# RWKV stage: the mix of current value and running state moves from GpSimd to VectorE

A Trainium2 kernel in raw Bass, reviewed for correctness before it was run.

## The reference

~~~python
import numpy as np
import jax
import jax.numpy as jnp
def _softmax(x, axis=-1):
    return jax.nn.softmax(x, axis=axis)
def _gelu(x):
    return jax.nn.gelu(x, approximate=True)
def _silu(x):
    return jax.nn.silu(x)
def _sigmoid(x):
    return jax.nn.sigmoid(x)
def _layernorm(x, axis=-1, eps=1e-05):
    m = jnp.mean(x, axis=axis, keepdims=True)
    v = jnp.var(x, axis=axis, keepdims=True)
    return (x - m) / jnp.sqrt(v + eps)
def _scatter_add(tgt, idx, src, axis=0):
    return tgt.at[idx].add(src)
def _segment_sum(src, seg, n):
    return jax.ops.segment_sum(src, seg, n)
kernel_name = 'mk_macaron_d2_jaxref_r8_3f34ee'
def setup_inputs(seed: int=0):
    np.random.seed(seed)
    _w = jnp.asarray
    def _L0_attn_setup():
        import jax, jax.numpy as jnp
        import numpy as np
        D_MODEL = 128
        N_HEADS = 16
        N_KV_HEADS = 4
        HEAD_DIM = 64
        S = 4
        W = 32
        B = 2
        T = 256
        def _sink_mask(seq_len, sink, window):
            t = jnp.arange(seq_len)
            i = t[:, None]
            j = t[None, :]
            sink_band = j < min(sink, seq_len)
            window_band = j >= jnp.maximum(i - window + 1, 0)
            causal = j <= i
            return causal & (sink_band | window_band)
        key = jax.random.key(seed)
        ks = jax.random.split(key, 5)
        scale = 0.02
        X = jax.random.normal(ks[0], (B, T, D_MODEL), dtype=jnp.float32)
        Wq = jax.random.normal(ks[1], (D_MODEL, N_HEADS * HEAD_DIM), dtype=jnp.float32) * scale
        Wk = jax.random.normal(ks[2], (D_MODEL, N_KV_HEADS * HEAD_DIM), dtype=jnp.float32) * scale
        Wv = jax.random.normal(ks[3], (D_MODEL, N_KV_HEADS * HEAD_DIM), dtype=jnp.float32) * scale
        Wo = jax.random.normal(ks[4], (N_HEADS * HEAD_DIM, D_MODEL), dtype=jnp.float32) * scale
        return {'X': X, 'Wq': Wq, 'Wk': Wk, 'Wv': Wv, 'Wo': Wo}
    _L0_attn_in = _L0_attn_setup()
    def _L0_ffn_setup():
        import jax, jax.numpy as jnp
        import numpy as np
        NUM_EXPERTS = 8
        TOP_K = 2
        D_MODEL = 128
        D_HID = 512
        BATCH, SEQ = (2, 256)
        key = jax.random.key(seed)
        ks = jax.random.split(key, 5)
        s = 0.02
        return {'x': jax.random.normal(ks[0], (BATCH, SEQ, D_MODEL), dtype=jnp.float32), 'Wg': jax.random.normal(ks[1], (D_MODEL, NUM_EXPERTS), dtype=jnp.float32) * s, 'bg': jnp.zeros((NUM_EXPERTS,), dtype=jnp.float32), 'W0': jax.random.normal(ks[2], (NUM_EXPERTS, D_MODEL, D_HID), dtype=jnp.float32) * s, 'b0': jnp.zeros((NUM_EXPERTS, D_HID), dtype=jnp.float32), 'W1': jax.random.normal(ks[3], (NUM_EXPERTS, D_MODEL, D_HID), dtype=jnp.float32) * s, 'b1': jnp.zeros((NUM_EXPERTS, D_HID), dtype=jnp.float32), 'W2': jax.random.normal(ks[4], (NUM_EXPERTS, D_HID, D_MODEL), dtype=jnp.float32) * s, 'b2': jnp.zeros((NUM_EXPERTS, D_MODEL), dtype=jnp.float32)}
    _L0_ffn_in = _L0_ffn_setup()
    def _L1_attn_setup():
        import jax, jax.numpy as jnp
        import numpy as np
        B, T, C = (8, 512, 128)
        LN_EPS = 1e-05
        NEG_INF = -1e+38
        def _ln(x, g, b):
            mu = jnp.mean(x, axis=-1, keepdims=True)
            var = jnp.mean(jnp.square(x - mu), axis=-1, keepdims=True)
            return (x - mu) * jax.lax.rsqrt(var + LN_EPS) * g + b
        def _shift(x):
            return jnp.concatenate([jnp.zeros_like(x[:, :1]), x[:, :-1]], axis=1)
        def _wkv(w, u, k, v):
            kt = jnp.moveaxis(k, 1, 0)
            vt = jnp.moveaxis(v, 1, 0)
            aa = jnp.zeros(k.shape[::2], k.dtype)
            bb = jnp.zeros(k.shape[::2], k.dtype)
            pp = jnp.full(k.shape[::2], NEG_INF, k.dtype)
            def step(carry, kv):
                aa, bb, pp = carry
                kk, vv = kv
                p = jnp.maximum(pp, u + kk)
                e1 = jnp.exp(pp - p)
                e2 = jnp.exp(u + kk - p)
                y = (e1 * aa + e2 * vv) / (e1 + e2)
                p2 = jnp.maximum(pp + w, w + kk)
                e1u = jnp.exp(pp + w - p2)
                e2u = jnp.exp(w + kk - p2)
                aa = e1u * aa + e2u * vv
                bb = e1u + e2u
                pp = p2 + jnp.log(bb)
                return ((aa, bb, pp), y)
            _, ys = jax.lax.scan(step, (aa, bb, pp), (kt, vt))
            return jnp.moveaxis(ys, 0, 1)
        key = jax.random.key(seed)
        ks = jax.random.split(key, 20)
        n = lambda i, sh, s=1.0: jax.random.normal(ks[i], sh, jnp.float32) * s
        un = lambda i, sh: jax.random.uniform(ks[i], sh, jnp.float32)
        return {'x': n(0, (B, T, C)), 'w': n(1, (C,), 0.01), 'u': n(2, (C,), 0.01), 'rk': un(3, (C,)), 'rv': un(4, (C,)), 'rr': un(5, (C,)), 'crk': un(6, (C,)), 'crr': un(7, (C,)), 'Wk': n(8, (C, C), 0.02), 'Wv': n(9, (C, C), 0.02), 'Wr': n(10, (C, C), 0.02), 'Wck': n(11, (4 * C, C), 0.02), 'Wcv': n(12, (C, 4 * C), 0.02), 'Wcr': n(13, (C, C), 0.02), 'ln1_g': jnp.ones((C,)), 'ln1_b': jnp.zeros((C,)), 'ln2_g': jnp.ones((C,)), 'ln2_b': jnp.zeros((C,))}
    _L1_attn_in = _L1_attn_setup()
    def _L1_ffn_setup():
        import jax, jax.numpy as jnp
        import numpy as np
        B, S, D, E, H, DO = (4, 256, 128, 8, 512, 128)
        TOP_K = 2
        LN_EPS = 1e-05
        key = jax.random.key(seed)
        ks = jax.random.split(key, 9)
        s = 0.02
        return {'x': jax.random.normal(ks[0], (B, S, D), dtype=jnp.float32), 'W1': jax.random.normal(ks[1], (E, D, H), dtype=jnp.float32) * s, 'b1': jnp.zeros((E, H), dtype=jnp.float32), 'W2': jax.random.normal(ks[2], (E, H, DO), dtype=jnp.float32) * s, 'b2': jnp.zeros((E, DO), dtype=jnp.float32), 'gate_W': jax.random.normal(ks[3], (D, E), dtype=jnp.float32) * s, 'shared_W': jax.random.normal(ks[4], (D, DO), dtype=jnp.float32) * s, 'shared_b': jnp.zeros((DO,), dtype=jnp.float32), 'gamma': jnp.ones((DO,), dtype=jnp.float32), 'beta': jnp.zeros((DO,), dtype=jnp.float32)}
    _L1_ffn_in = _L1_ffn_setup()
    _d = {'L0_attn_X': _L0_attn_in['X'], 'L0_attn_Wq': _L0_attn_in['Wq'], 'L0_attn_Wk': _L0_attn_in['Wk'], 'L0_attn_Wv': _L0_attn_in['Wv'], 'L0_attn_Wo': _L0_attn_in['Wo'], 'L0_ffn_Wg': _L0_ffn_in['Wg'], 'L0_ffn_bg': _L0_ffn_in['bg'], 'L0_ffn_W0': _L0_ffn_in['W0'], 'L0_ffn_b0': _L0_ffn_in['b0'], 'L0_ffn_W1': _L0_ffn_in['W1'], 'L0_ffn_b1': _L0_ffn_in['b1'], 'L0_ffn_W2': _L0_ffn_in['W2'], 'L0_ffn_b2': _L0_ffn_in['b2'], 'L1_attn_w': _L1_attn_in['w'], 'L1_attn_u': _L1_attn_in['u'], 'L1_attn_rk': _L1_attn_in['rk'], 'L1_attn_rv': _L1_attn_in['rv'], 'L1_attn_rr': _L1_attn_in['rr'], 'L1_attn_crk': _L1_attn_in['crk'], 'L1_attn_crr': _L1_attn_in['crr'], 'L1_attn_Wk': _L1_attn_in['Wk'], 'L1_attn_Wv': _L1_attn_in['Wv'], 'L1_attn_Wr': _L1_attn_in['Wr'], 'L1_attn_Wck': _L1_attn_in['Wck'], 'L1_attn_Wcv': _L1_attn_in['Wcv'], 'L1_attn_Wcr': _L1_attn_in['Wcr'], 'L1_attn_ln1_g': _L1_attn_in['ln1_g'], 'L1_attn_ln1_b': _L1_attn_in['ln1_b'], 'L1_attn_ln2_g': _L1_attn_in['ln2_g'], 'L1_attn_ln2_b': _L1_attn_in['ln2_b'], 'L1_ffn_W1': _L1_ffn_in['W1'], 'L1_ffn_b1': _L1_ffn_in['b1'], 'L1_ffn_W2': _L1_ffn_in['W2'], 'L1_ffn_b2': _L1_ffn_in['b2'], 'L1_ffn_gate_W': _L1_ffn_in['gate_W'], 'L1_ffn_shared_W': _L1_ffn_in['shared_W'], 'L1_ffn_shared_b': _L1_ffn_in['shared_b'], 'L1_ffn_gamma': _L1_ffn_in['gamma'], 'L1_ffn_beta': _L1_ffn_in['beta']}
    _x0 = _d['L0_attn_X']
    _d['L0_attn_X'] = jax.random.normal(jax.random.fold_in(jax.random.key(seed), 1), (8, 256, 128), dtype=_x0.dtype)
    del _x0
    return _d
def reference(L0_attn_X, L0_attn_Wq, L0_attn_Wk, L0_attn_Wv, L0_attn_Wo, L0_ffn_Wg, L0_ffn_bg, L0_ffn_W0, L0_ffn_b0, L0_ffn_W1, L0_ffn_b1, L0_ffn_W2, L0_ffn_b2, L1_attn_w, L1_attn_u, L1_attn_rk, L1_attn_rv, L1_attn_rr, L1_attn_crk, L1_attn_crr, L1_attn_Wk, L1_attn_Wv, L1_attn_Wr, L1_attn_Wck, L1_attn_Wcv, L1_attn_Wcr, L1_attn_ln1_g, L1_attn_ln1_b, L1_attn_ln2_g, L1_attn_ln2_b, L1_ffn_W1, L1_ffn_b1, L1_ffn_W2, L1_ffn_b2, L1_ffn_gate_W, L1_ffn_shared_W, L1_ffn_shared_b, L1_ffn_gamma, L1_ffn_beta):
    def _L0_attn_ref(X, Wq, Wk, Wv, Wo):
        import jax, jax.numpy as jnp
        import numpy as np
        D_MODEL = 128
        N_HEADS = 16
        N_KV_HEADS = 4
        HEAD_DIM = 64
        S = 4
        W = 32
        B = 2
        T = 256
        def _sink_mask(seq_len, sink, window):
            t = jnp.arange(seq_len)
            i = t[:, None]
            j = t[None, :]
            sink_band = j < min(sink, seq_len)
            window_band = j >= jnp.maximum(i - window + 1, 0)
            causal = j <= i
            return causal & (sink_band | window_band)
        b, t, _ = X.shape
        d = HEAD_DIM
        Q = (X @ Wq).reshape(b, t, N_HEADS, d)
        K = (X @ Wk).reshape(b, t, N_KV_HEADS, d)
        V = (X @ Wv).reshape(b, t, N_KV_HEADS, d)
        rep = N_HEADS // N_KV_HEADS
        K = jnp.repeat(K, rep, axis=2)
        V = jnp.repeat(V, rep, axis=2)
        scale = 1.0 / np.sqrt(d)
        logits = jnp.einsum('bthd,bshd->bhts', Q * scale, K)
        M = _sink_mask(t, S, W)[None, None]
        neg = jnp.finfo(logits.dtype).min
        masked = jnp.where(M, logits, neg)
        mx = jnp.max(masked, axis=-1, keepdims=True)
        exp = jnp.exp(masked - mx) * M.astype(logits.dtype)
        denom = jnp.maximum(jnp.sum(exp, axis=-1, keepdims=True), jnp.finfo(logits.dtype).tiny)
        P = exp / denom
        Y = jnp.einsum('bhts,bshd->bthd', P, V)
        return Y.reshape(b, t, N_HEADS * d) @ Wo
    def _L0_ffn_ref(x, Wg, bg, W0, b0, W1, b1, W2, b2):
        import jax, jax.numpy as jnp
        import numpy as np
        NUM_EXPERTS = 8
        TOP_K = 2
        D_MODEL = 128
        D_HID = 512
        BATCH, SEQ = (2, 256)
        n, s, d = x.shape
        gate_logits = x @ Wg + bg
        top_vals, top_idx = jax.lax.top_k(gate_logits, TOP_K)
        w = jax.nn.softmax(top_vals, axis=-1)
        combine = jnp.sum(jax.nn.one_hot(top_idx, NUM_EXPERTS, dtype=x.dtype) * w[..., None], axis=-2)
        xf = x.reshape(n * s, d)
        h = jnp.einsum('td,edh->eth', xf, W0) + b0[:, None, :]
        g = jax.nn.silu(jnp.einsum('td,edh->eth', xf, W1) + b1[:, None, :])
        y = jnp.einsum('eth,ehd->etd', h * g, W2) + b2[:, None, :]
        out = jnp.einsum('te,etd->td', combine.reshape(n * s, NUM_EXPERTS), y)
        return out.reshape(n, s, d)
    def _L1_attn_ref(x, w, u, rk, rv, rr, crk, crr, Wk, Wv, Wr, Wck, Wcv, Wcr, ln1_g, ln1_b, ln2_g, ln2_b):
        import jax, jax.numpy as jnp
        import numpy as np
        B, T, C = (8, 512, 128)
        LN_EPS = 1e-05
        NEG_INF = -1e+38
        def _ln(x, g, b):
            mu = jnp.mean(x, axis=-1, keepdims=True)
            var = jnp.mean(jnp.square(x - mu), axis=-1, keepdims=True)
            return (x - mu) * jax.lax.rsqrt(var + LN_EPS) * g + b
        def _shift(x):
            return jnp.concatenate([jnp.zeros_like(x[:, :1]), x[:, :-1]], axis=1)
        def _wkv(w, u, k, v):
            kt = jnp.moveaxis(k, 1, 0)
            vt = jnp.moveaxis(v, 1, 0)
            aa = jnp.zeros(k.shape[::2], k.dtype)
            bb = jnp.zeros(k.shape[::2], k.dtype)
            pp = jnp.full(k.shape[::2], NEG_INF, k.dtype)
            def step(carry, kv):
                aa, bb, pp = carry
                kk, vv = kv
                p = jnp.maximum(pp, u + kk)
                e1 = jnp.exp(pp - p)
                e2 = jnp.exp(u + kk - p)
                y = (e1 * aa + e2 * vv) / (e1 + e2)
                p2 = jnp.maximum(pp + w, w + kk)
                e1u = jnp.exp(pp + w - p2)
                e2u = jnp.exp(w + kk - p2)
                aa = e1u * aa + e2u * vv
                bb = e1u + e2u
                pp = p2 + jnp.log(bb)
                return ((aa, bb, pp), y)
            _, ys = jax.lax.scan(step, (aa, bb, pp), (kt, vt))
            return jnp.moveaxis(ys, 0, 1)
        xa = _ln(x, ln1_g, ln1_b)
        xp = _shift(xa)
        xk = xa * rk + xp * (1.0 - rk)
        xv = xa * rv + xp * (1.0 - rv)
        xr = xa * rr + xp * (1.0 - rr)
        k = jnp.einsum('btc,dc->btd', xk, Wk)
        v = jnp.einsum('btc,dc->btd', xv, Wv)
        r = jnp.einsum('btc,dc->btd', xr, Wr)
        wkv = _wkv(w, u, k, v)
        x1 = x + jax.nn.sigmoid(r) * wkv
        xb = _ln(x1, ln2_g, ln2_b)
        xpb = _shift(xb)
        xck = xb * crk + xpb * (1.0 - crk)
        xcr = xb * crr + xpb * (1.0 - crr)
        kc = jnp.square(jax.nn.relu(jnp.einsum('btc,dc->btd', xck, Wck)))
        vc = jnp.einsum('bth,dh->btd', kc, Wcv)
        out = x1 + jax.nn.sigmoid(jnp.einsum('btc,dc->btd', xcr, Wcr)) * vc
        return out
    def _L1_ffn_ref(x, W1, b1, W2, b2, gate_W, shared_W, shared_b, gamma, beta):
        import jax, jax.numpy as jnp
        import numpy as np
        B, S, D, E, H, DO = (4, 256, 128, 8, 512, 128)
        TOP_K = 2
        LN_EPS = 1e-05
        d = x.shape[-1]
        flat = x.reshape(-1, d)
        n_exp = gate_W.shape[-1]
        probs = jax.nn.softmax(flat @ gate_W, axis=-1)
        topk_w, topk_idx = jax.lax.top_k(probs, TOP_K)
        topk_w = topk_w / topk_w.sum(axis=-1, keepdims=True)
        combine = (jax.nn.one_hot(topk_idx, n_exp, dtype=flat.dtype) * topk_w[..., None]).sum(axis=1)
        out = 0.5 * jax.nn.gelu(flat @ shared_W + shared_b, approximate=False)
        for e in range(n_exp):
            h = jax.nn.gelu(flat @ W1[e] + b1[e], approximate=False)
            out = out + combine[:, e:e + 1] * (h @ W2[e] + b2[e])
        mean = out.mean(axis=-1, keepdims=True)
        var = ((out - mean) ** 2).mean(axis=-1, keepdims=True)
        out = (out - mean) * jax.lax.rsqrt(var + LN_EPS) * gamma + beta
        return out.reshape(*x.shape[:-1], out.shape[-1])
    x = L0_attn_X
    x = x + 0.5 * _L0_ffn_ref(_layernorm(x, axis=-1), L0_ffn_Wg, L0_ffn_bg, L0_ffn_W0, L0_ffn_b0, L0_ffn_W1, L0_ffn_b1, L0_ffn_W2, L0_ffn_b2)
    x = x + _L0_attn_ref(_layernorm(x, axis=-1), L0_attn_Wq, L0_attn_Wk, L0_attn_Wv, L0_attn_Wo)
    x = x + 0.5 * _L0_ffn_ref(_layernorm(x, axis=-1), L0_ffn_Wg, L0_ffn_bg, L0_ffn_W0, L0_ffn_b0, L0_ffn_W1, L0_ffn_b1, L0_ffn_W2, L0_ffn_b2)
    x = x + 0.5 * _L1_ffn_ref(_layernorm(x, axis=-1), L1_ffn_W1, L1_ffn_b1, L1_ffn_W2, L1_ffn_b2, L1_ffn_gate_W, L1_ffn_shared_W, L1_ffn_shared_b, L1_ffn_gamma, L1_ffn_beta)
    x = x + _L1_attn_ref(_layernorm(x, axis=-1), L1_attn_w, L1_attn_u, L1_attn_rk, L1_attn_rv, L1_attn_rr, L1_attn_crk, L1_attn_crr, L1_attn_Wk, L1_attn_Wv, L1_attn_Wr, L1_attn_Wck, L1_attn_Wcv, L1_attn_Wcr, L1_attn_ln1_g, L1_attn_ln1_b, L1_attn_ln2_g, L1_attn_ln2_b)
    x = x + 0.5 * _L1_ffn_ref(_layernorm(x, axis=-1), L1_ffn_W1, L1_ffn_b1, L1_ffn_W2, L1_ffn_b2, L1_ffn_gate_W, L1_ffn_shared_W, L1_ffn_shared_b, L1_ffn_gamma, L1_ffn_beta)
    return x
_drawn_inputs = setup_inputs
def setup_inputs(seed=0):
    import zlib
    import numpy as np
    out = dict(_drawn_inputs(seed))
    spreads = {'L0_ffn_bg': (0.0, 0.1),
     'L0_ffn_b0': (0.0, 0.333),
     'L0_ffn_b1': (0.0, 0.1),
     'L0_ffn_b2': (0.0, 0.1),
     'L1_attn_ln1_g': (1.0, 0.2),
     'L1_attn_ln1_b': (0.0, 0.1),
     'L1_attn_ln2_g': (1.0, 0.6),
     'L1_attn_ln2_b': (0.0, 0.8),
     'L1_ffn_b1': (0.0, 0.1),
     'L1_ffn_b2': (0.0, 0.1),
     'L1_ffn_shared_b': (0.0, 0.1),
     'L1_ffn_gamma': (1.0, 0.2),
     'L1_ffn_beta': (0.0, 0.1)}
    factors = {'L0_attn_Wq': 2.934,
     'L0_attn_Wk': 3.5,
     'L1_attn_w': 3.759,
     'L1_attn_u': 64.0,
     'L1_attn_rk': 4.862,
     'L1_attn_rv': 4.073,
     'L1_attn_rr': 4.351,
     'L1_attn_crk': 7.741,
     'L1_attn_crr': 8.0,
     'L1_attn_Wk': 3.881,
     'L1_attn_Wr': 3.5,
     'L1_attn_Wck': 6.738,
     'L1_attn_Wcv': 5.531,
     'L1_attn_Wcr': 8.0}
    for name, (base, spread) in spreads.items():
        noise = np.random.default_rng([zlib.crc32(name.encode()), seed]).standard_normal(out[name].shape)
        drawn = base * np.exp(spread * noise) if base else spread * noise
        out[name] = jnp.asarray(drawn.astype(out[name].dtype))
    for name, factor in factors.items():
        out[name] = (out[name] * factor).astype(out[name].dtype)
    return out
~~~

## The kernel before

This version passed the check below.

Parts that the change does not touch are left out, as marked.

~~~python
import concourse.bass as bass
from concourse import mybir
from contextlib import ExitStack
F32 = mybir.dt.float32
R32 = mybir.dt.float32r
U32 = mybir.dt.uint32
B16 = mybir.dt.bfloat16
I32 = mybir.dt.int32
ALU = mybir.AluOpType
ACT = mybir.ActivationFunctionType
AX = mybir.AxisListType
P = 128
B, T, D = 8, 256, 128
NT = B * T // P
NBLK = 4
TPB = NT // NBLK
BC = TPB * P
E = 8
HC = 4
EPS = 1e-5
TS = P
NTILE = (2 * NT * P + E * (TS - 1)) // TS
NA = -(-NTILE // 2) * 2
SLOTS_BASE = 2 * NT * P
PIECES = 4
PER = 2 * NT // PIECES
WSLOTS, XSLOTS, LAG = 5, 6, 3
PLACES, PLAG, OUT, HIDS = 7, 7, 4, 12
GLU_COLS = 3 * 512 + 2 * HC + 1
MLP_COLS = 2 * 512 + HC + 1
HD, KVH = 64, 4
QW, SINK, WK = 29, 4, 60
QB = -(-T // QW)
KEYS = SINK + WK
ROWS = 4 * QW
LEFT = WK - QW
XAW = LEFT + QB * QW
QPAD = QB * QW
PADS = 8
HIDDEN = -(2.0 ** 126)
ATTN_COLS = 1024 + 256 + 256 + 1024
QCOL, KCOL, VCOL, OCOL = 0, 1024, 1280, 1536
MASKED = -3.0e38
TINY = 1.1754943508222875e-38
KW, VW, RW, CKW, CRW, CVW, RWKV_COLS = 0, 128, 256, 384, 896, 1024, 1536
C_W, C_U, C_RK, C_RV, C_RR, C_CRK, C_CRR, C_G1, C_B1, C_G2, C_B2, N_COLS = range(12)
NEG_INF = -1e38
# ... lines 48 to 75 left out
OF_ONE_KIND = ("_act", "_shared", "_shared_act", "_shared_back", "_shared_out", "_out_var", "_out_rstd", "_out_shift", "_out_norm") + tuple(
    f"_w_in{i}" for i in range(PLACES))
OUT_SLOT, IN_SLOT, SLOTS = 3, 3 + NBLK, 3 + 2 * NBLK
# ... lines 79 to 89 left out
def build_program(nc, x_in, glu_pack, glu_gate, glu_gate_b, mlp_pack, mlp_gate, mlp_shared, mlp_rows,
                  attn_pack, rwkv_pack, rwkv_cols, out, stages=("glu", "attn", "glu", "mlp", "rwkv", "mlp")):
    ctx = ExitStack()
    with ctx:
        def sb(name, shape, dt=F32):
            return ctx.enter_context(nc.sbuf_tensor(name, shape, dt))
        sems = {}
        def sem(name):
            if name not in sems:
                sems[name] = ctx.enter_context(nc.semaphore(name))
# ... lines 100 to 117 left out
        xn_dram = nc.dram_tensor("xn_rows", [NT * P, D], F32)
        v_rows = nc.dram_tensor("v_rows", [2 * NBLK * 2 * XAW, 256], F32)
        y_dram = nc.dram_tensor("y_rows", [NTILE * TS, D], F32)
        banks = [ctx.enter_context(nc.psum_tensor(f"bank{i}", [P, 512], F32)) for i in range(8)]
        TRS = banks[6:8]
        TR = TRS[0]
        YD = [banks[4][:, 0:TS], banks[5][:, 0:TS]]
        XT, YO = banks[6][:, 0:TS], banks[7][:, 0:TS]
        TURNS = [banks[6][:, 0:TS], banks[3][:, 0:TS], banks[7][:, 0:TS]]
# ... lines 127 to 130 left out
        OFFS, TOTS, TABLE = banks[4][:, 0:E], banks[4][:, E:2 * E], banks[4][:, 64:64 + 2 * NA]
# ... lines 132 to 178 left out
        def shared_place(*tensors):
            with ExitStack() as place:
                return [place.enter_context(nc.sbuf_tensor(n, s, d)) for n, s, d in tensors]
# ... lines 182 to 202 left out
        def overlapped(x):
            first = x[:, :, 0:WK]
            return bass.AP(first.tensor, first.offset, [list(first.ap[0]), list(first.ap[1]), [QW, QB], [1, WK]])
        (xa, xb_f, xin, kf, vf, rf, mm, t1, t2, ss, aa, qf, zf, relu, kc, sig, outs) = shared_place(
            ("xa", [P, 2, 2, T + 1], F32), ("xb", [P, 2, 2, T + 1], F32), ("xin", [P, NT, D], F32),
            ("kf", [P, B, T], F32), ("vf", [P, B, T], F32), ("rf", [P, B, T], F32), ("mm", [P, B, T + 1], F32),
            ("t1", [P, B, T], F32), ("t2", [P, B, T], F32), ("ss", [P, B, T + 1], F32), ("aa", [P, B, T + 1], F32),
            ("qf", [P, B, T], F32), ("zf", [P, B, T], F32), ("relu", [P, 2, BC], F32), ("kc", [P, 4, BC], F32), ("sig", [P, 2, BC], F32),
            ("outs", [P, 2, BC], F32))
        order = [(Stage(kind, stages[:n].count(kind), sum(k in ("glu", "mlp") for k in stages[:n])), kind)
# ... lines 213 to 256 left out
        def normalise(v, st, name, src, n, slot=0, dst=None):
            v.wait_ge(sem(st + name + "_rstd"), st.at(name + "_rstd", n + 1))
            dst = dst or (lambda t: xn_tok[:, slot, t, :])
            for t in range(TPB):
                ins = nc.vector.tensor_scalar(dst(t), src(t), meanvar[:, slot, t, 0:1], rstd[:, slot, t:t + 1],
                                              ALU.subtract, ALU.mult)
            return ins
        def layernorm(v, st, name, src, n, dst=None):
# ... lines 265 to 292 left out
        def entry_shift(v, n, st, b):
            v.wait_ge(sem(st + "_in_rstd"), st.at("_in_rstd", b + 1))
            nc.vector.scalar_tensor_tensor(shift_in[:, b, :], meanvar[:, OUT_SLOT + b, :, 0], -1.0, scale_in[:, b, :],
                                           ALU.mult, ALU.mult).then_inc(sem(st + "_in_shift"), 1)
        def entry_norm(act, n, st, b):
            act.wait_ge(sem(st + "_in_shift"), st.at("_in_shift", b + 1))
# ... lines 299 to 302 left out
        def last_norm(v, n, st):
# ... lines 304 to 306 left out
            for t in range(TPB):
                ins = nc.vector.tensor_scalar(xm_tok[:, TPB * b + t, :], x_tok[:, TPB * b + t, :],
                                              meanvar[:, OUT_SLOT + b, t, 0:1], scale_in[:, b, t:t + 1],
                                              ALU.subtract, ALU.mult)
            ins.then_inc(sem(st + "_in_norm"), 1)
        def entry_copy(act, n, st, b):
# ... lines 313 to 368 left out
        def attn_weight(i):
# ... lines 370 to 372 left out
            if rest:
                nc.vector.wait_ge(sem("attn_w_ready"), i)
                ins = nc.vector.tensor_tensor(al[:, cols], attn_raw[:, cols], ah[:, cols].bitcast(F32), ALU.subtract)
            else:
                ins = nc.vector.tensor_copy(ah[:, cols], attn_raw[:, cols])
# ... lines 378 to 440 left out
        def plain_tail_dve(v, n, st, m):
# ... lines 442 to 444 left out
            def out_shift(b):
                v.wait_ge(sem(st + "_out" + "_rstd"), st.at("_out_rstd", b + 1))
                nc.vector.scalar_tensor_tensor(shift_in[:, b, :], meanvar[:, OUT_SLOT + b, :, 0], -1.0,
                                               rstd[:, OUT_SLOT + b, :], ALU.mult, ALU.mult).then_inc(
                    sem(st + "_out_shift"), 1)
            def out_add(b):
                tb = tail_block(b)
                v.wait_ge(sem(st + "_out_norm"), st.at("_out_norm", b + 1))
                link(nc.vector.tensor_tensor(sh_tok[:, tb, :], sh_tok[:, tb, :],
                                             half_gamma[:, :].unsqueeze(1).broadcast_to([P, TPB, D]), ALU.mult))
                nc.vector.tensor_tensor(x_tok[:, tb, :], x_tok[:, tb, :], sh_tok[:, tb, :], ALU.add).then_inc(
                    x_done(n), 1)
# ... lines 457 to 690 left out
        def masks(v):
# ... lines 692 to 694 left out
            for r in range(1, 4):
                link(nc.vector.tensor_scalar(row_at[:, 1:2], row_at[:, 0:1], float(QW), float(-QW),
                                             ALU.is_ge, ALU.mult))
                link(nc.vector.tensor_tensor(row_at[:, 0:1], row_at[:, 0:1], row_at[:, 1:2], ALU.add))
            nc.vector.tensor_scalar(seen[:, 0, :], key_at[:, :], row_at[:, 0:1], None, ALU.is_ge)
            link(nc.vector.tensor_scalar_add(row_at[:, 1:2], row_at[:, 0:1], float(LEFT)))
            link(nc.vector.tensor_scalar(seen[:, 1, :], key_at[:, :], row_at[:, 1:2], None, ALU.is_le))
            link(nc.vector.tensor_tensor(seen[:, 2, :], seen[:, 0, :], seen[:, 1, :], ALU.mult))
            for q in range(2):
                link(nc.vector.tensor_scalar(seen[:, q, :], key_at[:, :], float(SINK + LEFT - QW * q), None, ALU.is_ge))
                link(nc.vector.tensor_tensor(seen[:, q, :], seen[:, q, :], seen[:, 2, :], ALU.mult))
            nc.vector.memset(seen[:, 1:3, 0:SINK], 1.0)
            link(nc.vector.tensor_scalar_add(row_at[:, 1:2], row_at[:, 0:1], -float(SINK)))
            link(nc.vector.tensor_scalar(seen[:, 0, 0:SINK], key_at[:, 0:SINK], row_at[:, 1:2], None, ALU.is_le))
            nc.vector.tensor_scalar(mask[:, :, :], seen[:, :, :], -1.0, -HIDDEN, ALU.add, ALU.mult).then_inc(
                sem("mask_ready"), 1)
        def constants(v):
            v.wait_ge(sem("small_in"), 16 * 5)
            nc.vector.tensor_scalar(one_minus[:, :], mix_cols[:, C_RK:C_RK + 5], -1.0, 1.0, ALU.mult, ALU.add)
            nc.vector.tensor_scalar_mul(half_u[:, :], mix_cols[:, C_U:C_U + 1], 0.5)
            nc.vector.tensor_scalar_mul(half_gamma[:, :], half_gamma[:, :], 0.5)
            nc.vector.tensor_scalar_mul(half_beta[:, :], half_beta[:, :], 0.5).then_inc(sem("const_ready"), 1)
            v.wait_ge(sem("const_ready"), 1)
        def moe_dve(v, n, st, m):
# ... lines 719 to 744 left out
            for k in range(2):
                link(nc.vector.tensor_reduce(top[:, k, :], logits[:, :, :].rearrange(flip), AX.X, ALU.max))
                if k:
                    nc.vector.tensor_tensor(gap[:, :], top[:, 0, :], top[:, 1, :], ALU.subtract).then_inc(
                        sem(st + "_gap"), 1)
                link(nc.vector.tensor_tensor(pick[:, :, :], logits[:, :, :], by_token(top[:, k, :]), ALU.is_equal))
                link(nc.vector.tensor_tensor(pick[:, :, :], pick[:, :, :], weights8, ALU.mult))
                link(nc.vector.tensor_reduce(first8[:, k, :], pick[:, :, :].rearrange(flip), AX.X, ALU.max))
                link(nc.vector.tensor_tensor(chosen[:, k, :, :], weights8, by_token(first8[:, k, :]), ALU.is_equal))
                if k == 0:
                    link(nc.vector.scalar_tensor_tensor(logits[:, :, :], chosen[:, 0, :, :], MASKED, logits[:, :, :],
                                                        ALU.mult, ALU.add))
            link(nc.vector.tensor_tensor(pick[:, :, :], chosen[:, 0, :, :], chosen[:, 1, :, :], ALU.add))
            ins = nc.vector.tensor_tensor_scan(incl[:, :, :].rearrange("p e t -> p (e t)"),
                                               not_first[:, :, :].rearrange("p e t -> p (e t)"),
                                               pick[:, :, :].rearrange("p e t -> p (e t)"), 0.0, ALU.mult, ALU.add)
            ins.then_inc(sem(st + "_incl"), 1)
            v.wait_ge(sem(st + "_incl"), st.at("_incl", 1))
            nc.vector.tensor_tensor(rank[:, :, :], incl[:, :, :], pick[:, :, :], ALU.subtract)
            v.wait_ge(sem(st + "_offs"), st.at("_offs", 1))
            link(nc.vector.tensor_scalar_add(over[:, :], TOTS, TS - 1.0))
            link(nc.vector.tensor_scalar(over[:, :], over[:, :], -TS, None, ALU.bitwise_and))
            link(nc.vector.tensor_tensor_scan(upto[:, :], ones_sq[:, 0:E], over[:, :], 0.0, ALU.mult, ALU.add))
            link(nc.vector.tensor_tensor(room[:, :], upto[:, :], over[:, :], ALU.subtract))
            grid = [1, NTILE, E]
            nc.vector.tensor_tensor(te_cmp[0:1, :, :], tile_at[0:1, 0:NTILE].unsqueeze(2).broadcast_to(grid),
# ... lines 771 to 776 left out
            for k in range(2):
                ins = nc.vector.tensor_tensor(place[:, k, :, :], chosen[:, k, :, :], rank[:, :, :], ALU.mult)
            link(ins)
            link(nc.vector.tensor_reduce(pos[:, :, :], place[:, :, :, :].rearrange("p k e t -> p k t e"), AX.X, ALU.add))
            link(nc.vector.tensor_copy(pos_i[:, :], pos[:, :, :].rearrange("p k t -> p (k t)")))
            link(nc.vector.tensor_scalar(pos_r[:, :], pos_i[:, :], P - 1, None, ALU.bitwise_and))
            nc.vector.tensor_copy(pos_b[:, :], pos_r[:, :])
            link(nc.vector.tensor_tensor(pos_a[:, :], pos_i[:, :], pos_r[:, :], ALU.subtract))
            hi, lo = [P, NA, PER], [P, P, PER]
            for i in range(PIECES):
# ... lines 787 to 793 left out
                nc.vector.tensor_tensor(oh_a[:, i, 1, :, :], eq_a[:, i, :, :],
                                        code_t[:, ts].unsqueeze(1).broadcast_to(hi), ALU.mult).then_inc(
                    sem(st + "_onehot"), 1)
            v.wait_ge(sem(st + "_table"), st.at("_table", 1))
# ... lines 798 to 801 left out
            s = 0.5 * m.combine_scale
            nc.vector.tensor_scalar(w_tok[:, 0, :], tanh_gap[:, :], s, s, ALU.mult, ALU.add)
            link(nc.vector.tensor_scalar(w_tok[:, 1, :], tanh_gap[:, :], -s, s, ALU.mult, ALU.add))
            if not m.gated:
                for b in range(NBLK):
# ... lines 807 to 811 left out
            def chunk(j, c):
# ... lines 813 to 816 left out
                nc.vector.scalar_tensor_tensor(
                    hid[:, k % 4, :], banks[k % 4][:, TS:2 * TS], weight(m, j, m.bias_lin + c, 1),
                    act_ring[:, k % 4, :], ALU.add, ALU.mult).then_inc(sem(st + "_hid"), 1)
            def tile_out(j):
                v.wait_ge(sem(st + "_yT"), st.at("_yT", j + 1))
# ... lines 822 to 855 left out
        ITEMS = [x for slot in attn_items(0) for x in slot]
        NI = len(ITEMS)
# ... lines 858 to 861 left out
        PAIRS = NBLK * QB
        VG = 3
# ... lines 864 to 890 left out
        def attn_pool(pool, n, st, m):
# ... lines 892 to 900 left out
            def normal(u):
                pool.wait_ge(sem(st + "_rowinv"), st.at("_rowinv", u + 1))
                pr = probs[0:ROWS, u % 4, :, :]
                pool.tensor_tensor(pr, pr, rowinv[0:ROWS, u % 4, :].unsqueeze(2).broadcast_to([ROWS, 8, KEYS]),
                                   ALU.mult).then_inc(sem(st + "_probs"), 1)
            for i in range(NBLK):
                for q in range(QB):
# ... lines 908 to 1116 left out
        def attn_dve(v, n, st, m):
# ... lines 1118 to 1130 left out
            def low(i):
                v.wait_ge(sem(st + "_xh"), st.at("_xh", i + 1))
                nc.vector.tensor_tensor(xa_l[:, :], banks[7][:, :], xa_h[:, :].bitcast(F32), ALU.subtract).then_inc(
                    sem(st + "_xl"), 1)
            def project(i, item):
# ... lines 1136 to 1158 left out
            def centre(u):
# ... lines 1160 to 1164 left out
                nc.vector.tensor_tensor(scores[0:ROWS, u % 2, :, :], sc,
                                        rowmax[0:ROWS, u % 2, :].unsqueeze(2).broadcast_to(wide),
                                        ALU.subtract).then_inc(sem(st + "_centred"), 1)
            def sums(u):
                v.wait_ge(sem(st + "_exp"), st.at("_exp", u + 1))
                link(nc.vector.tensor_reduce(rowsum[0:ROWS, u % 2, :], probs[0:ROWS, u % 4, :, :], AX.X, ALU.add))
                link(nc.vector.tensor_scalar_max(rowsum[0:ROWS, u % 2, :], rowsum[0:ROWS, u % 2, :], TINY))
                if u >= 4:
                    v.wait_ge(sem(st + "_probs"), st.at("_probs", u - 3))
                nc.vector.reciprocal(rowinv[0:ROWS, u % 4, :], rowsum[0:ROWS, u % 2, :]).then_inc(sem(st + "_rowinv"), 1)
            def leave(i):
                v.wait_ge(sem(st + "_wo"), st.at("_wo", i + 1))
                xb = x_tok[:, TPB * i:TPB * (i + 1), :]
                nc.vector.tensor_tensor(xb, xb, banks[7][:, :].rearrange("p (t d) -> p t d", d=D),
                                        ALU.add).then_inc(x_done(n), 1)
            enter(0)
            clear_keys(0, 0)
            low(0)
            clear_keys(0, 1)
            v.wait_ge(sem(st + "_pad"), st.at("_pad", PADS))
            project(0, "K0")
            project(0, "K1")
            key_windows(0, 0)
            key_windows(0, 1)
            for i in range(NBLK):
                for q in range(QB):
                    u = QB * i + q
                    centre(u)
                    if q == 0 and i + 1 < NBLK:
                        enter(i + 1)
                    if q == 1 and i + 1 < NBLK:
                        low(i + 1)
                    if u:
                        sums(u - 1)
                    if i == 0 and q in (1, 2):
                        clear_keys(1, q - 1)
                    if i + 1 < NBLK:
                        for item in attn_items(i)[q]:
                            project(i + 1, item)
                        if q in (4, 5):
                            key_windows(i + 1, q - 4)
                    if q == 3 and i:
                        leave(i - 1)
                    if leads(n) and i + 1 == NBLK:
                        if q in (0, 1, 4):
                            entry_moments(v, n + 1, order[n + 1][0], (0, 1, 4).index(q))
                        if q in (1, 2, 5):
                            entry_shift(v, n + 1, order[n + 1][0], (1, 2, 5).index(q))
            sums(PAIRS - 1)
            leave(NBLK - 1)
        def rwkv_raw(sp):
            sp.dma_start(rwkv_in, rwkv_pack).then_inc(sem("rwkv_in"), 16)
        def rwkv_weight(i):
            nc.vector.wait_ge(sem("rwkv_in"), 16)
            if i < 10:
                side, j = divmod(i, 5)
                lo, hi = ((KW, VW), (VW, RW), (RW, CKW), (CKW, CRW), (CRW, CVW))[j]
                scale = mix_cols[:, C_RK + j:C_RK + j + 1] if side == 0 else one_minus[:, j:j + 1]
                ins = nc.vector.tensor_scalar_mul(mix_w[:, side, lo:hi], rwkv_in[:, lo:hi], scale)
            else:
                ins = nc.vector.tensor_scalar_mul(cv_w[:, :], rwkv_in[:, CVW:RWKV_COLS], 0.5)
            ins.then_inc(sem("rwkv_w_ready"), 1)
        def rwkv_sp(sp, n, st, m):
            if not prepared(n):
                if n:
                    sp.wait_ge(x_done(n - 1), x_at(n - 1, NBLK))
                rwkv_raw(sp)
        def seqs(b):
            return slice(2 * b, 2 * b + 2)
        def two(ap):
            return ap.rearrange("p (s t) -> p s t", s=2)
        def rwkv_pool(pool, n, st, m):
            if n and not prepared(n):
                pool.wait_ge(x_done(n - 1), x_at(n - 1, NBLK))
            def first_powers(b):
                pool.wait_ge(sem(st + "_in_var"), st.at("_in_var", b + 1))
                pool.tensor_tensor(rstd2[:, b, :, :], var2[:, b, :, :],
                                   neghalf[:, :].unsqueeze(1).broadcast_to([P, 2, TPB]), ALU.pow).then_inc(
                    sem(st + "_in_rstd"), 1)
            def sum_and_difference(b):
                pool.wait_ge(sem(st + "_aa"), st.at("_aa", b + 1))
                pool.tensor_tensor(zf[:, seqs(b), :], vf[:, seqs(b), :], aa[:, seqs(b), 0:T], ALU.subtract)
                pool.tensor_tensor(vf[:, seqs(b), :], vf[:, seqs(b), :], aa[:, seqs(b), 0:T], ALU.add).then_inc(
                    sem(st + "_va"), 1)
            def second_power(b):
                rstd_pool(pool, st, "_ln2", b, 2)
            def outer_residual(b):
                pool.wait_ge(sem(st + "_x1"), st.at("_x1", b + 1))
                xb, x1 = x_tok[:, TPB * b:TPB * (b + 1), :], xin[:, TPB * b:TPB * (b + 1), :]
                pool.tensor_tensor(xb, xb, x1, ALU.add).then_inc(sem(st + "_x_x1"), 1)
            if prepared(n):
                power = plain_tail_pool(pool, n - 1, order[n - 1][0])
                power(0)
                power(1)
                power(2)
            first_powers(0)
            for x, value in ((xa[:, :, :, 0:1], 0.0), (xb_f[:, :, :, 0:1], 0.0), (mm[:, :, 0:1], NEG_INF),
                             (ss[:, :, 0:1], 1.0), (aa[:, :, 0:1], 0.0)):
                pool.memset(x, value).then_inc(sem(st + "_pad"), 1)
            if prepared(n):
                power(3)
                first_powers(1)
                first_powers(2)
                first_powers(3)
            else:
                for b in range(1, NBLK):
                    first_powers(b)
            for b in range(NBLK):
                sum_and_difference(b)
                second_power(b)
                outer_residual(b)
            if leads(n):
                for b in range(NBLK - 1):
                    entry_power(pool, n + 1, order[n + 1][0], b)
        def rwkv_act(act, n, st, m):
            def enter(b):
                act.wait_ge(sem(st + "_xaT"), st.at("_xaT", b + 1))
                if b >= 2:
                    act.wait_ge(sem(st + "_kvr"), st.at("_kvr", 3 * (b - 1)))
                act.activation(xa[:, b % 2, :, 1:T + 1], two(banks[6][:, :]), ACT.Identity, scale=mix_cols[:, C_G1:C_G1 + 1],
                               bias=mix_cols[:, C_B1:C_B1 + 1]).then_inc(sem(st + "_xa"), 1)
            def take(b, j):
                dst, scale = ((kf, 1.0), (vf, 0.25), (rf, 1.0))[j]
                act.wait_ge(sem(st + "_kvr"), st.at("_kvr", 3 * b + j + 1))
                act.activation(dst[:, seqs(b), :], two(banks[j][:, :]), ACT.Copy, scale=scale).then_inc(
                    sem(st + "_kvr_read"), 1)
            def residual(b):
                act.wait_ge(sem(st + "_ln1_norm"), st.at("_ln1_norm", b + 1))
                for t in range(TPB):
                    ins = act.activation(xin[:, TPB * b + t, :], x_tok[:, TPB * b + t, :], ACT.Identity,
                                         bias=shift2[:, b, t:t + 1], scale=rstd2[:, b, 0, t:t + 1])
                ins.then_inc(sem(st + "_xin"), 1)
            def decays(b, r):
                act.wait_ge(sem(st + "_clip"), st.at("_clip", CLIPS.index((b, r)) + 1))
                act.activation(t1[:, seqs(b), :], t1[:, seqs(b), :], ACT.Exp, scale=-1.0)
                act.activation(t2[:, seqs(b), :], t2[:, seqs(b), :], ACT.Exp).then_inc(sem(st + f"_decay{r}"), 1)
            def log_sum(b):
                act.wait_ge(sem(st + "_ss"), st.at("_ss", b + 1))
                act.activation(qf[:, seqs(b), :], ss[:, seqs(b), 0:T], ACT.Ln).then_inc(sem(st + "_ln_ss"), 1)
            def shares(b):
                act.wait_ge(sem(st + "_clip"), st.at("_clip", CLIPS.index((b, 1)) + 1))
                act.activation(qf[:, seqs(b), :], kf[:, seqs(b), :], ACT.Tanh, scale=0.5, bias=half_u[:, :]).then_inc(
                    sem(st + "_q"), 1)
            def gate(b):
                act.wait_ge(sem(st + "_kvr_read"), st.at("_kvr_read", 3 * b + 3))
                act.activation(rf[:, seqs(b), :], rf[:, seqs(b), :], ACT.Tanh, scale=0.5).then_inc(sem(st + "_gate"), 1)
            def second(b):
                act.wait_ge(sem(st + "_xbT"), st.at("_xbT", b + 1))
                if b >= 2:
                    act.wait_ge(sem(st + "_ck"), st.at("_ck", HC * (b - 1)))
                act.activation(xb_f[:, b % 2, :, 1:T + 1], two(banks[6][:, :]), ACT.Identity,
                               scale=mix_cols[:, C_G2:C_G2 + 1], bias=mix_cols[:, C_B2:C_B2 + 1]).then_inc(
                    sem(st + "_xb"), 1)
            def squares(b, c):
                k = HC * b + c
                act.wait_ge(sem(st + "_ck"), st.at("_ck", k + 1))
                act.activation(relu[:, k % 2, :], banks[3 + k % 2][:, :], ACT.Relu).then_inc(sem(st + "_relu"), 1)
                if k >= 4:
                    act.wait_ge(sem(st + "_cv"), st.at("_cv", k - 3))
                act.wait_ge(sem(st + "_relu"), st.at("_relu", k + 1))
                act.activation(kc[:, k % 4, :], relu[:, k % 2, :], ACT.Square).then_inc(sem(st + "_kc"), 1)
            def out_gate(b):
                act.wait_ge(sem(st + "_cr"), st.at("_cr", b + 1))
                if b >= 2:
                    act.wait_ge(sem(st + "_out"), st.at("_out", b - 1))
                act.activation(sig[:, b % 2, :], banks[2][:, :], ACT.Tanh, scale=0.5).then_inc(sem(st + "_sig"), 1)
            enter(0)
            take(0, 0)
            take(0, 1)
            take(0, 2)
            enter(1)
            decays(0, 0)
            take(1, 0)
            take(1, 1)
            log_sum(0)
            enter(2)
            residual(0)
            decays(1, 0)
            decays(0, 1)
            take(1, 2)
            take(2, 0)
            enter(3)
            take(2, 1)
            gate(0)
# ... lines 1349 to 1405 left out
        def rwkv_pe(pe, n, st, m):
# ... lines 1407 to 1424 left out
            def back(b):
                pe.wait_ge(sem(st + "_z"), st.at("_z", b + 1))
                if b:
                    pe.wait_ge(sem(st + "_x1"), st.at("_x1", b))
                turned(banks[7], lambda t: zf[:, 2 * b + t // 2, t % 2 * P:(t % 2 + 1) * P]).then_inc(
                    sem(st + "_zT"), 1)
            def second(b):
# ... lines 1432 to 1494 left out
                elif leads(n):
                    entry_turn(pe, n + 1, order[n + 1][0], 0)
                down(b, 0)
                up(b, 2)
                if b + 1 == NBLK and leads(n):
                    entry_gates(pe, n + 1, order[n + 1][0], 0)
                    entry_turn(pe, n + 1, order[n + 1][0], 1)
                down(b, 1)
                up(b, 3)
                if b + 1 < NBLK:
                    second(b + 1)
                elif leads(n):
                    entry_gates(pe, n + 1, order[n + 1][0], 1)
                    entry_turn(pe, n + 1, order[n + 1][0], 2)
                down(b, 2)
                down(b, 3)
            if leads(n):
                entry_gates(pe, n + 1, order[n + 1][0], 2)
        CLIPS = [(0, 0), (1, 0), (0, 1), (2, 0), (1, 1), (3, 0), (2, 1), (3, 1)]
        def rwkv_dve(v, n, st, m):
            w_cols = mix_cols[:, C_W:C_W + 1].broadcast_to([P, T])
            def stats_in(b):
                v.wait_ge(x_done(n - 1), x_at(n - 1, b + 1))
                for t in range(TPB):
                    ins = nc.vector.bn_stats(stats[:, IN_SLOT + b, t, :], x_tok[:, TPB * b + t, :])
                link(ins)
                for t in range(TPB):
                    ins = nc.vector.bn_aggr(meanvar[:, IN_SLOT + b, t, :], stats[:, IN_SLOT + b, t, :])
                link(ins)
                nc.vector.tensor_scalar_add(var2[:, b, 0, :], meanvar[:, IN_SLOT + b, :, 1], EPS)
                nc.vector.tensor_scalar(var2[:, b, 1, :], meanvar[:, IN_SLOT + b, :, 1], 1.0 + EPS, EPS * EPS, ALU.mult,
                                        ALU.add).then_inc(sem(st + "_in_var"), 1)
            def norm_in(b):
                v.wait_ge(sem(st + "_in_rstd"), st.at("_in_rstd", b + 1))
                nc.vector.scalar_tensor_tensor(shift2[:, b, :], meanvar[:, IN_SLOT + b, :, 0], -1.0, rstd2[:, b, 0, :],
                                               ALU.mult, ALU.mult)
                if b:
                    v.wait_ge(sem(st + "_xaT"), st.at("_xaT", b))
                for t in range(TPB):
                    ins = nc.vector.tensor_scalar(xn_tok[:, 0, t, :], x_tok[:, TPB * b + t, :],
                                                  meanvar[:, IN_SLOT + b, t, 0:1], rstd2[:, b, 1, t:t + 1],
                                                  ALU.subtract, ALU.mult)
                ins.then_inc(sem(st + "_ln1_norm"), 1)
            def clips(b):
                gap = kf[:, seqs(b), :]
                nc.vector.tensor_scalar_max(t1[:, seqs(b), :], gap, 0.0)
                nc.vector.tensor_scalar_min(t2[:, seqs(b), :], gap, 0.0).then_inc(sem(st + "_clip"), 1)
            def peaks(b):
                if b == 0:
                    v.wait_ge(sem(st + "_pad"), st.at("_pad", 5))
                v.wait_ge(sem(st + "_kvr_read"), st.at("_kvr_read", 3 * b + 1))
                for s in range(2 * b, 2 * b + 2):
                    ins = nc.vector.tensor_tensor_scan(mm[:, s, 1:T + 1], kf[:, s, :], w_cols, NEG_INF, ALU.max, ALU.add)
                link(ins)
                link(nc.vector.tensor_tensor(kf[:, seqs(b), :], kf[:, seqs(b), :], mm[:, seqs(b), 0:T], ALU.subtract))
                clips(b)
            def sums(b):
                v.wait_ge(sem(st + "_decay0"), st.at("_decay0", b + 1))
                for s in range(2 * b, 2 * b + 2):
                    ins = nc.vector.tensor_tensor_scan(ss[:, s, 1:T + 1], t1[:, s, :], t2[:, s, :], 1.0, ALU.mult, ALU.add)
                ins.then_inc(sem(st + "_ss"), 1)
            def gaps(b):
                v.wait_ge(sem(st + "_ln_ss"), st.at("_ln_ss", b + 1))
                link(nc.vector.tensor_tensor(kf[:, seqs(b), :], kf[:, seqs(b), :], qf[:, seqs(b), :], ALU.subtract))
                clips(b)
            def mixes(b):
                v.wait_ge(sem(st + "_decay1"), st.at("_decay1", b + 1))
                v.wait_ge(sem(st + "_kvr_read"), st.at("_kvr_read", 3 * b + 2))
                link(nc.vector.tensor_tensor(t2[:, seqs(b), :], t2[:, seqs(b), :], vf[:, seqs(b), :], ALU.mult))
                for s in range(2 * b, 2 * b + 2):
                    ins = nc.vector.tensor_tensor_scan(aa[:, s, 1:T + 1], t1[:, s, :], t2[:, s, :], 0.0, ALU.mult, ALU.add)
                ins.then_inc(sem(st + "_aa"), 1)
            def gated(b):
                z = zf[:, seqs(b), :]
                v.wait_ge(sem(st + "_q"), st.at("_q", b + 1))
                v.wait_ge(sem(st + "_va"), st.at("_va", b + 1))
                link(nc.vector.tensor_tensor(z, z, qf[:, seqs(b), :], ALU.mult))
                link(nc.vector.tensor_tensor(z, z, vf[:, seqs(b), :], ALU.add))
                v.wait_ge(sem(st + "_gate"), st.at("_gate", b + 1))
                nc.vector.scalar_tensor_tensor(z, rf[:, seqs(b), :], 1.0, z, ALU.add, ALU.mult).then_inc(sem(st + "_z"), 1)
            def first_sum(b):
                v.wait_ge(sem(st + "_zT"), st.at("_zT", b + 1))
                v.wait_ge(sem(st + "_xin"), st.at("_xin", b + 1))
                x1 = xin[:, TPB * b:TPB * (b + 1), :]
                nc.vector.tensor_tensor(x1, x1, banks[7][:, :].rearrange("p (t d) -> p t d", d=D), ALU.add).then_inc(
                    sem(st + "_x1"), 1)
                v.wait_ge(sem(st + "_x1"), st.at("_x1", b + 1))
                moments(v, st, "_ln2", lambda t: xin[:, TPB * b + t, :], 2)
            def second_norm(b):
                if b:
                    v.wait_ge(sem(st + "_xbT"), st.at("_xbT", b))
                normalise(v, st, "_ln2", lambda t: xin[:, TPB * b + t, :], b, 2,
                          lambda t: xn_tok[:, 1, t, :]).then_inc(sem(st + "_ln2_norm"), 1)
            def leave(b):
                v.wait_ge(sem(st + "_cv"), st.at("_cv", HC * (b + 1)))
                v.wait_ge(sem(st + "_sig"), st.at("_sig", b + 1))
                nc.vector.scalar_tensor_tensor(outs[:, b % 2, :], sig[:, b % 2, :], 1.0, banks[5][:, :], ALU.add,
                                               ALU.mult).then_inc(sem(st + "_out"), 1)
                v.wait_ge(sem(st + "_out"), st.at("_out", b + 1))
                v.wait_ge(sem(st + "_x_x1"), st.at("_x_x1", b + 1))
                xb = x_tok[:, TPB * b:TPB * (b + 1), :]
                nc.vector.tensor_tensor(xb, xb, outs[:, b % 2, :].rearrange("p (t d) -> p t d", d=D), ALU.add).then_inc(
                    x_done(n), 1)
            if not prepared(n):
                for i in range(11):
                    rwkv_weight(i)
            if prepared(n):
                out_moments, out_shift, out_add = plain_tail_dve(v, n - 1, order[n - 1][0], MLP)
                out_moments(0)
                out_moments(1)
                out_shift(0)
                out_moments(2)
                out_shift(1)
                out_add(0)
                stats_in(0)
                out_moments(3)
                out_shift(2)
                out_add(1)
                out_shift(3)
                norm_in(0)
                stats_in(1)
                out_add(2)
                stats_in(2)
                norm_in(1)
                peaks(0)
                out_add(3)
                stats_in(3)
                norm_in(2)
            else:
                stats_in(0)
                norm_in(0)
                stats_in(1)
                stats_in(2)
                norm_in(1)
                peaks(0)
                stats_in(3)
                norm_in(2)
            sums(0)
            peaks(1)
            gaps(0)
            norm_in(3)
            sums(1)
            mixes(0)
            peaks(2)
            gated(0)
            gaps(1)
            first_sum(0)
            sums(2)
            second_norm(0)
            mixes(1)
            peaks(3)
            gated(1)
            gaps(2)
# ... lines 1648 to 1671 left out
        GLU, MLP = Moe("glu", True), Moe("mlp", False)
# ... lines 1673 to 1774 left out
def kernel(**inputs):
# ... lines 1776 to 1779 left out
    args = [nc.dram_tensor(n, x.shape, mybir.dt.from_np(x.dtype), kind="ExternalInput").ap()
            for n, x in arrays.items()]
    args.append(nc.dram_tensor("out", (B, T, D), F32, kind="ExternalOutput").ap())
# ... lines 1783 to 1785 left out
~~~

## The change

The step that blends the current value with the running state computed `(v - a) * q + (v + a)`, with the difference and the sum made on GpSimd and the rest on VectorE. The change writes the same blend as `(q + 1) * v - (q - 1) * a`, using two `scalar_tensor_tensor` instructions and one subtraction, all on VectorE. This removes two GpSimd instructions per block and the `_va` handshake, while VectorE gains one instruction. GpSimd keeps only the powers, the pads and the outer residual in this stage.

~~~diff
--- before.py
+++ after.py
@@ -1240,13 +1240,8 @@
                 pool.wait_ge(sem(st + "_in_var"), st.at("_in_var", b + 1))
                 pool.tensor_tensor(rstd2[:, b, :, :], var2[:, b, :, :],
                                    neghalf[:, :].unsqueeze(1).broadcast_to([P, 2, TPB]), ALU.pow).then_inc(
                     sem(st + "_in_rstd"), 1)
-            def sum_and_difference(b):
-                pool.wait_ge(sem(st + "_aa"), st.at("_aa", b + 1))
-                pool.tensor_tensor(zf[:, seqs(b), :], vf[:, seqs(b), :], aa[:, seqs(b), 0:T], ALU.subtract)
-                pool.tensor_tensor(vf[:, seqs(b), :], vf[:, seqs(b), :], aa[:, seqs(b), 0:T], ALU.add).then_inc(
-                    sem(st + "_va"), 1)
             def second_power(b):
                 rstd_pool(pool, st, "_ln2", b, 2)
             def outer_residual(b):
                 pool.wait_ge(sem(st + "_x1"), st.at("_x1", b + 1))
@@ -1269,9 +1264,8 @@
             else:
                 for b in range(1, NBLK):
                     first_powers(b)
             for b in range(NBLK):
-                sum_and_difference(b)
                 second_power(b)
                 outer_residual(b)
             if leads(n):
                 for b in range(NBLK - 1):
@@ -1566,11 +1560,14 @@
                 ins.then_inc(sem(st + "_aa"), 1)
             def gated(b):
                 z = zf[:, seqs(b), :]
                 v.wait_ge(sem(st + "_q"), st.at("_q", b + 1))
-                v.wait_ge(sem(st + "_va"), st.at("_va", b + 1))
-                link(nc.vector.tensor_tensor(z, z, qf[:, seqs(b), :], ALU.mult))
-                link(nc.vector.tensor_tensor(z, z, vf[:, seqs(b), :], ALU.add))
+                v.wait_ge(sem(st + "_aa"), st.at("_aa", b + 1))
+                vb = vf[:, seqs(b), :]
+                nc.vector.scalar_tensor_tensor(z, qf[:, seqs(b), :], 1.0, vb, ALU.add, ALU.mult)
+                link(nc.vector.scalar_tensor_tensor(vb, qf[:, seqs(b), :], 1.0, aa[:, seqs(b), 0:T], ALU.subtract,
+                                                    ALU.mult))
+                link(nc.vector.tensor_tensor(z, z, vb, ALU.subtract))
                 v.wait_ge(sem(st + "_gate"), st.at("_gate", b + 1))
                 nc.vector.scalar_tensor_tensor(z, rf[:, seqs(b), :], 1.0, z, ALU.add, ALU.mult).then_inc(sem(st + "_z"), 1)
             def first_sum(b):
                 v.wait_ge(sem(st + "_zT"), st.at("_zT", b + 1))
~~~

## The check

The check is the build for the chip, then a run in the instruction-level simulator with its race detector on. The run must end, and the outputs must be finite and agree with the reference within bounds. The ways it can end:

A. it passes
B. a data race: two accesses to the same memory (SBUF, PSUM or DRAM) that nothing orders, a PSUM bank conflict among them
C. a semaphore race: a wait that different increments can meet, or an increment or clear that is not ordered with a wait and can change what the wait sees
D. deadlock or hang: instructions wait on each other for ever, whether the build finds the cycle, the simulator stops, or the run times out
E. NaN or inf turns up in an output or on the way
F. wrong values: finite, but they differ from the reference by more than the check allows
G. a read of memory that was never written or still holds another tile's data, or an access out of bounds
H. the build refuses the kernel: no space, an operand or instruction that the hardware rules do not allow, or a check of the builder such as low-precision accumulation
I. the chip stops the program with an error

## The review, before the run

**Algebra and operand order.** The old code gave (v−a)q + (v+a) = (q+1)v + (1−q)a. The new code forms z = (q+1)·v and vb = (q−1)·a, then z − vb, which is the same expression. The existing line `scalar_tensor_tensor(z, rf[...], 1.0, z, ALU.add, ALU.mult)` fixes the argument order as (in0 op0 scalar) op1 in1, and both new calls follow it. The 0.25 on `vf` in `take` is untouched and reaches `aa` through `mixes`, as before. Rounding changes by a few fp32 ulps only.

**vf.** ACT writes it in `take(b, 1)`. `mixes(b)` waits `_kvr_read` at 3b+2 on VectorE and runs before `gated(b)`, so the new direct read is ordered. In the visible code nothing reads `vf` after `gated`, so overwriting it as scratch loses nothing.

**aa.** The two scans of `mixes(b)` write columns 1..T, and the second increments `_aa`. `gated(b)` now waits `_aa` at b+1, which VectorE has already issued, so it cannot block. Column 0 is GpSimd's fifth pad memset. `peaks(0)` waits `_pad` at 5 on VectorE long before, so the read of `aa[:, seqs(b), 0:T]` touches written, ordered memory.

**qf.** `_q` at b+1 is still awaited. ACT's `Ln` result in the same slice was consumed by `gaps(b)` before `clips` released `shares(b)`. The second new read of `qf` comes before `_z`, so it ends no later than the old sequence did.

**Dependencies inside VectorE.** The Trainium skill, in "VectorE: DVE Perf Modes", says program order does not make a same-engine read-after-write safe.
- `z - vb` reads the outputs of the first and second instruction. The `link` sits on the second and covers the first by in-order completion. `stats_in` uses the same form: a loop of `bn_stats`, then one `link(ins)`.
- The final `(rf + 1) * z` follows the `link` on the subtraction.
- The first instruction reads `vb` and the second overwrites it with no wait between. This is a write after a read in one in-order queue. The old GpSimd pair had the same shape: `zf = vf - aa`, then `vf = vf + aa`, with no wait, and that version passed. Precedent on VectorE itself is not visible in the excerpt, so this place deserves the least trust.

**zf.** It lies in a `shared_place`, so its bytes belong to other stages too. The old first write was on GpSimd after `_aa`, hence after VectorE's `mixes(b)`. The new write is later on VectorE itself. GpSimd's older compute is covered because `norm_in(3)`, which runs before `mixes(0)`, waits `_in_rstd` at 4, and GpSimd signals that after its earlier compute instructions. PE reads `zf` only after `_z`, which is still on the last instruction. Each b has its own slice, so no trip reuses one.

**Later reuse of the places.** All accesses to `vf`, `aa`, `qf` and `zf` by VectorE end before `_z` and `x_done(n)`, both incremented by that engine afterwards. Removing GpSimd's accesses only removes obligations.

**Counts and deadlock.** `_va` loses its four increments and its one visible waiter together. A waiter in omitted lines would hang, but none is suggested by the buffers. `_aa` has one incrementer, four increments, and waits at 1 to 4. GpSimd's `second_power(b)` and `outer_residual(b)` still wait on `_ln2` and `_x1`, which depend on VectorE, and VectorE no longer waits on GpSimd in `gated`. The graph loses edges and gains no cycle. `link` is used twice per block, as before.

**Build rules.** All operands are fp32 in SBUF starting at partition 0. `aa[:, seqs(b), 0:T]` has two free dimensions with a row step of 257. No visible `scalar_tensor_tensor` has a pattern that cannot merge, but two free dimensions is small, and `tensor_tensor` already uses the same pattern on `mm`. GpSimd never touches PSUM here.

Chances: A 92, B 3, C 0.5, D 1.5, E 0.3, F 1, G 0.4, H 1, I 0.3.

Forecast: A

## The result

The version failed with a data race.

~~~text
RaceCondition: Single-core race (core 0)
WRITE(vf) without proper synchronization with prior op READ(vf) which is DVE instruction #1193, but this WRITE is only synchronized with DVE instructions through #1190.
Prior Instruction I-16213 : DVE TensorScalarPtr wait:S[rwkv_aa]>=1 out=[dt.float32@zf_set:[[2048, 128], [1, 512]]] in=[dt.float32@qf_set:[[2048, 128], [1, 512]], 1, dt.float32@vf_set:[[2048, 128], [1, 512]]] op0=AluOpType.add reverse0=False op1=AluOpType.mult reverse1=False apply_transpose=False is_tensor_scalar_addr=False is_scalar_tensor_tensor=True is_tensor_tensor_scan=False negate_second_output=False 
Current Instruction I-16214 : DVE TensorScalarPtr out=[dt.float32@vf_set:[[2048, 128], [1, 512]]] in=[dt.float32@qf_set:[[2048, 128], [1, 512]], 1, dt.float32@aa_set:[[2056, 128], [257, 2], [1, 256]]] op0=AluOpType.subtract reverse0=False op1=AluOpType.mult reverse1=False apply_transpose=False is_tensor_scalar_addr=False is_scalar_tensor_tensor=True is_tensor_tensor_scan=False negate_second_output=False  update:S[dve_chain]++1
~~~

## The repair

A later version passed the same check. Against the failing version:

~~~diff
--- before.py
+++ after.py
@@ -1558,21 +1558,22 @@
                 for s in range(2 * b, 2 * b + 2):
                     ins = nc.vector.tensor_tensor_scan(aa[:, s, 1:T + 1], t1[:, s, :], t2[:, s, :], 0.0, ALU.mult, ALU.add)
                 ins.then_inc(sem(st + "_aa"), 1)
             def gated(b):
                 z = zf[:, seqs(b), :]
                 v.wait_ge(sem(st + "_q"), st.at("_q", b + 1))
                 v.wait_ge(sem(st + "_aa"), st.at("_aa", b + 1))
                 vb = vf[:, seqs(b), :]
                 nc.vector.scalar_tensor_tensor(z, qf[:, seqs(b), :], 1.0, vb, ALU.add, ALU.mult)
-                link(nc.vector.scalar_tensor_tensor(vb, qf[:, seqs(b), :], 1.0, aa[:, seqs(b), 0:T], ALU.subtract,
+                low = t2[:, seqs(b), :]
+                link(nc.vector.scalar_tensor_tensor(low, qf[:, seqs(b), :], 1.0, aa[:, seqs(b), 0:T], ALU.subtract,
                                                     ALU.mult))
-                link(nc.vector.tensor_tensor(z, z, vb, ALU.subtract))
+                link(nc.vector.tensor_tensor(z, z, low, ALU.subtract))
                 v.wait_ge(sem(st + "_gate"), st.at("_gate", b + 1))
                 nc.vector.scalar_tensor_tensor(z, rf[:, seqs(b), :], 1.0, z, ALU.add, ALU.mult).then_inc(sem(st + "_z"), 1)
             def first_sum(b):
                 v.wait_ge(sem(st + "_zT"), st.at("_zT", b + 1))
                 v.wait_ge(sem(st + "_xin"), st.at("_xin", b + 1))
                 x1 = xin[:, TPB * b:TPB * (b + 1), :]
                 nc.vector.tensor_tensor(x1, x1, banks[7][:, :].rearrange("p (t d) -> p t d", d=D), ALU.add).then_inc(
                     sem(st + "_x1"), 1)
                 v.wait_ge(sem(st + "_x1"), st.at("_x1", b + 1))
~~~

## Why

**The fault.** In `gated(b)` two adjacent VectorE instructions use `vf` with no wait between them:

- `nc.vector.scalar_tensor_tensor(z, qf[:, seqs(b), :], 1.0, vb, ALU.add, ALU.mult)` reads `vf`.
- `link(nc.vector.scalar_tensor_tensor(vb, qf[:, seqs(b), :], 1.0, aa[:, seqs(b), 0:T], ALU.subtract, ALU.mult))` overwrites the same slice.

This is a write after a read on one engine. The body of `link` is left out, but the tool shows the second instruction with `update:S[dve_chain]++1` and no wait of its own. A `link` therefore orders what follows the wrapped instruction. It does not order the wrapped instruction against the one before it, and the first instruction has no `link`.

**How the numbers come about.** The first instruction carries `wait:S[rwkv_aa]>=1`. `_aa` rises once per block, so this is `gated(0)`. In the call order `peaks(2)` stands directly before it. The last compute instructions before the read are the linked subtraction on `kf` in `peaks(2)`, then the two unlinked instructions of `clips(2)`.

If the tool's index counts compute instructions only, the linked subtraction is #1190, the clips are #1191 and #1192, and the read of `vf` is #1193. That agrees with `only synchronized with DVE instructions through #1190`. The waits in `gated(0)` take VectorE no further: `_aa` at 1 points back to `mixes(0)`, and `_q` at 1 rests on the clip made by `gaps(0)`. Both come before `peaks(2)`.

**What the repair does.** The line `low = t2[:, seqs(b), :]` and the new destination `low` remove the fault. `gated` no longer writes `vf`, so no read of it is left to overtake. The third instruction subtracts `low` in place of `vb`, which only follows the product to its new place. This cures the hazard: the conflicting pair no longer exists.

The new destination is safe because of a wait that was already there. The last readers of `t2` for block b are the scans of `mixes(b)`. The second scan increments `_aa`, and `gated(b)` waits for `_aa` at b+1 before it writes. The visible writers of that slice are `clips(b)`, ACT's `decays` and the linked multiply in `mixes(b)`, all ahead of those scans.

The algebra, the `qf` and `aa` reads, the removal of the two GpSimd instructions and the loss of `_va` have nothing to do with the message. The repaired version keeps all of them and passes. It also keeps one `link` on the second instruction covering the first one's write of `z`, so that reliance was sound for the checker.

Putting `link` around the first instruction should also order the pair, at the price of a wait for its completion. That was not run.

**What is not settled.** The earlier GpSimd pair read `vf` in one instruction and overwrote it in the next, also without a visible wait, and passed. Why the checker accepted it there is not shown. The Trainium skill, in "GPSIMD Engine Reference", says each core finishes its share of one instruction before starting the next, so an elementwise pair on the same partitions is ordered within a core. That fits, but nothing printed shows that the checker uses this rule. Whether the simulated values would have been wrong is not shown either.

## On a chip

Nothing shown establishes harm on a chip: the Trainium skill, in "VectorE: DVE Perf Modes", measures stale reads after an unsynchronised write on VectorE, but reports no case of a later instruction's write overtaking an earlier instruction's read. Both instructions walk the same slice of `vf` in the same order, so harm looks unlikely, but no run on a chip is shown.

## The review in hindsight

The review found the exact pair: "The first instruction reads `vb` and the second overwrites it with no wait between." It called this the place that deserves the least trust, yet gave B only 3. The step that went wrong is the next one: "This is a write after a read in one in-order queue." It assumed that queue order satisfies the race detector for such a pair. The support it gave came from another engine: "The old GpSimd pair had the same shape".

The visible VectorE code gave reason to doubt this. `peaks` puts `link(ins)` between the scans that read `kf` and the instruction that overwrites it. That wait is also needed for `mm`, so it is a hint and no proof. In two other visible places, an unlinked instruction is followed by one that does not overwrite its inputs: `clips` fills `t1` and then `t2` from one input, and `pos_b` and `pos_a` are two outputs. The new pair departs from that.

"`link` is used twice per block, as before" compared a count where the position mattered. The new sequence has three ordered steps ahead of the gate: read `vf`, overwrite it, subtract. The two links wrap the second and third only, so no wait stands between the first and the second.

The checks of the algebra, the `_aa` wait, the covering of the first write of `z` by the `link` on the second instruction, and the absence of a deadlock agree with the repaired version, which keeps all of them.

## What to carry to other kernels

When work moves from one engine to another, check every overlap again on the new engine. For each VectorE instruction that overwrites a buffer, find the wait that covers each engine's last read of it, VectorE's own instruction directly before included; a semaphore increment on the overwriting instruction comes too late. Scratch space whose last readers are already behind an existing wait, as `t2` was behind `_aa`, can avoid a further wait; check its earlier writers and any later reader as well.
